# A change to a kernel

A Trainium2 kernel in Tile. Each change is traced through the code before it is run; then its result is given, and at the end why.

## The kernel

This version passes the check below. Parts that the changes do not touch are left out, as marked.

~~~python
from contextlib import ExitStack
import concourse.bass as bass
import concourse.tile as tile
from concourse import mybir
from concourse.masks import make_identity
from concourse._compat import with_exitstack
F32 = mybir.dt.float32
I32 = mybir.dt.int32
AF = mybir.ActivationFunctionType
ALU = mybir.AluOpType
AX = mybir.AxisListType
PSUM = bass.MemoryType.PSUM
P = 128
B, N, C = 4, 1024, 256
NT = N // P
CC = C // P
H, D, L = 16, 16, 64
# ... lines 18 to 22 left out
RSQRT_SEED = float(0x5F3759DF - (1 << 31))
# ... lines 24 to 58 left out
def bcast(ap, axis, n):
    shape = list(ap.shape)
    shape.insert(axis, n)
    return ap.unsqueeze(axis).to_broadcast(shape)
# ... lines 63 to 82 left out
def normal_rows(k, pool, dst, x, mv, root):
    nc = k.nc
    n = dst.shape[1]
# ... lines 86 to 153 left out
def modulated_rows(k, layer, part, sc, w, ps, pool):
# ... lines 155 to 164 left out
    nc.vector.tensor_scalar(sign, g, 0.0, 2.0, ALU.is_ge, ALU.mult)
# ... lines 166 to 176 left out
        for layer, part in ((0, 1), (0, 2), (1, 0), (1, 1), (1, 2)):
# ... lines 178 to 191 left out
def spread_rows(k, pool, layer, part, which, name, b0=0, nb=B):
    t = pool.tile([P, nb, C], F32, tag=name, name=name, bufs=1)
    lo = (3 * which + part) * C
    k.nc.sync.dma_start(t, bcast(k.rows[layer][b0 : b0 + nb, lo : lo + C], 0, P))
    return t
def add_gated(k, b, t, n, value, gate):
    nc = k.nc
    nc.gpsimd.tensor_tensor(value, value, bcast(gate, 1, n), ALU.mult)
# ... lines 200 to 243 left out
def attention0(ctx, k, a, after_rows=lambda b, t, n: None):
# ... lines 245 to 252 left out
    class Spread:
        early, turn = True, 0
        def tile(self, shape, dtype, tag=None, name=None):
            self.turn += 1
            if self.early and self.turn % 4:
                full = ps_s.tile([P, 2, 512], dtype, tag="s", name=name)[:, 0, :]
            else:
                full = ps_m.tile([P, 512], dtype, tag="m", name=name)
            size = 1
            for n in shape[1:]:
                size *= n
            full = full[: shape[0], :size]
            if len(shape) == 2:
                return full
            names = "abc"[: len(shape) - 1]
            return full.rearrange(
                f"p ({' '.join(names)}) -> p {' '.join(names)}", **dict(zip(names, shape[1:]))
            )
    misc = Spread()
    def of_turn(pool, shape, name, turn):
        return pool.tile(shape, F32, tag=f"{name}_{turn}", name=name, bufs=1)
# ... lines 274 to 279 left out
    of_turn(early, [P, N], "qT", 0)
    for o in range(2):
        of_turn(early, [P, N], f"kT{o}", (2 * B - 2) % 3)
    for o in range(2):
        of_turn(early, [P, N], f"kT{o}", (2 * B - 3) % 3)
# ... lines 285 to 287 left out
    vs = [
        pool.tile([P, NT, (H + 1) * (D + 1)], F32, tag=f"v{i}", name=f"v{i}")
# ... lines 290 to 293 left out
    def load_gate():
        nc.sync.dma_start(gate, bcast(k.rows[0][:, GATE * C : GATE * C + C], 0, P))
# ... lines 296 to 301 left out
    for v in vs:
        nc.gpsimd.memset(by_head(v)[:, :, :, D], 1.0)
        nc.gpsimd.memset(by_head(v)[:, :, H, :D], 1.0)
    recs = wp.tile([P, 8 * B, 16], F32, tag="recs", name="recs")
    hTs, ready, turned, wgs = {}, {}, {}, {}
    def keys_and_values(b, hT):
        lat = early.tile([P, N], F32, tag="ln_xn", name="lat")
# ... lines 309 to 318 left out
        for n in range(4):
            g, hf = n // 2, n % 2
            if hf == 0:
                ready[b, g] = [
                    of_turn(kT_pool(2 * b + g), [P, N], f"kT{o}", (2 * b + g) % 3) for o in range(2)
# ... lines 324 to 341 left out
            nc.scalar.copy(
                by_head(vs[b % 2])[:, 2 * n : 2 * n + 2, :H, :D],
                ps[:, 1].rearrange("p (t h d) -> p t h d", h=H, d=D),
            )
            yield 1
    def prepare(b, g):
        if g == 0:
            hT = hTs[b] = early.tile([P, CC, N], F32, tag="hT", name="hT")
# ... lines 350 to 352 left out
        qT = of_turn(qT_pool(2 * b + g), [P, N], "qT", g)
# ... lines 354 to 365 left out
    def scores(b, g, unit):
# ... lines 367 to 378 left out
        for ps in pair:
            pT = work.tile([P, 2, 512], F32, tag="pT", name="pT", bufs=7)
            nc.scalar.activation(pT, ps, AF.Exp, scale=1.0 / L**0.5)
            for _, _, _, c0, _, diagonal in unit:
                if diagonal:
                    nc.gpsimd.affine_select(
                        out=pT[:, :, c0 : c0 + P], in_=pT[:, :, c0 : c0 + P],
                        compare_op=ALU.is_ge, fill=0.0, base=0,
# ... lines 387 to 390 left out
    def finish(b, g, o, qc, po, onT):
        sq = work.tile([P, 16, 32], F32, tag="sq", name="sq", bufs=1)
        nc.vector.transpose(sq.rearrange("p c j -> p (c j)"), po)
        rec = recs[:, 8 * b + 4 * g + 2 * o + qc]
# ... lines 395 to 397 left out
        nc.vector.tensor_tensor(turned[qc][:, :, o], sq[:, :, :D], bcast(rec, 2, D), ALU.mult)
# ... lines 399 to 403 left out
    def gated_weights(b):
        wg = wgs[b] = work.tile([P, CC, C], F32, tag="wg", name="wg", bufs=1)
        nc.gpsimd.tensor_tensor(wg, wo, bcast(gate[:, b], 1, CC), ALU.mult)
# ... lines 407 to 426 left out
    def sums():
        t0 = 0
        for n, (b, g, (us, chunks), upto) in enumerate(PARTS):
            if g == 0 and n < 2 * B:
                onT = work.tile([P, CC, N], F32, tag="onT", name="onT", bufs=1)
# ... lines 432 to 443 left out
                        )
                finish(b, g, o, qc, po, onT)
            if g == 1:
                if b not in wgs:
                    gated_weights(b)
                around.append(project(b, onT, t0, upto))
                after_rows(b, t0, upto - t0)
                t0 = upto % NT
    k.misc = misc
    around.append(prepare(0, 0))
    with k.tc.manual_schedule(engines={mybir.EngineType.DVE}):
        while around:
            k.around.step()
    misc.early = False
    around.append(
        modulation(
            k, (a["wmod0"], a["wmod1"]),
            lambda: k.tc.tile_pool(name="mod", bufs=1, reuse_waits="tile"), misc, load_gate,
        )
    )
    with k.tc.manual_schedule(engines={mybir.EngineType.Pool, mybir.EngineType.DVE}):
        summing = sums()
        wanted = next(summing)
        for i, (n, b, g, u, unit) in enumerate(units):
            if u == 0 and n < 2 * B:
                while not isinstance(ready.get((b, g)), tuple):
                    k.around.step()
                coming = (b, 1) if g == 0 else (b + 1, 0)
                if coming[0] < B:
                    around.insert(0, prepare(*coming))
            while wanted is not None and wanted <= i - 3:
# ... lines 475 to 480 stand in the diff
            pass
        misc.early = True
# ... lines 483 to 488 stand in the diff
    nc.vector.tensor_scalar(recs, recs, 1.0 / SUM_LO, None, ALU.is_le)
    nc.vector.tensor_tensor(good, good, recs, ALU.mult)
    nc.vector.tensor_reduce(count, good, AX.X, ALU.add)
def out_of_bounds(k, pool, psum):
    nc = k.nc
    ones = pool.tile([P, 1], F32, tag="ones", name="ones")
    flag = pool.tile([1, 1], I32, tag="flag", name="flag")
    nc.gpsimd.memset(ones, 1.0)
    good = pool.tile([P, 1], F32, tag="good", name="good")
    nc.vector.tensor_reduce(good, k.good, AX.X, ALU.add)
    ps = psum.tile([1, 1], F32, tag="ps_good", name="ps_good")
    nc.tensor.matmul(ps, lhsT=good, rhs=ones, start=True, stop=True)
    nc.vector.tensor_scalar(flag, ps, float(3 * B * N * H) - 0.5, None, ALU.is_lt)
    return nc.values_load(
        flag[0:1, 0:1], min_val=0, max_val=1,
        skip_runtime_bounds_check_because="the result of a comparison",
    )
def attention0_general(ctx, k, a):
    nc = k.nc
    k.xn_bufs = 1
    wp = ctx.enter_context(k.tc.tile_pool(name="a0_w", bufs=1, reuse_waits="tile"))
    k.work = work = ctx.enter_context(k.tc.tile_pool(name="a0_work", bufs=2, reuse_waits="tile"))
    ps_s = ctx.enter_context(k.tc.tile_pool(name="a0_ps_s", bufs=2, space=PSUM, reuse_waits="tile"))
    ps_t = ctx.enter_context(k.tc.tile_pool(name="a0_ps_t", bufs=2, space=PSUM, reuse_waits="tile"))
    ps_o = ctx.enter_context(k.tc.tile_pool(name="a0_ps_o", bufs=2, space=PSUM, reuse_waits="tile"))
    wq = wp.tile([P, CC, NG * P], F32, tag="wq", name="wq")
    wkd = wp.tile([L, C], F32, tag="wkd", name="wkd")
    wvd = wp.tile([L, C], F32, tag="wvd", name="wvd")
    q2l = wp.tile([L, NG * P], F32, tag="q2l", name="q2l")
    vup = wp.tile([L, C], F32, tag="vup", name="vup")
    wo = wp.tile([P, CC, C], F32, tag="wo", name="wo")
# ... lines 520 to 535 left out
    nc.gpsimd.affine_select(
        out=mask[:, 512 - P :], in_=mask[:, 512 - P :], compare_op=ALU.is_ge, fill=NEG,
# ... lines 538 to 541 left out
    nc.gpsimd.affine_select(
        out=maskT, in_=maskT, compare_op=ALU.is_ge, fill=NEG,
# ... lines 544 to 554 left out
    def prepare(b, g):
        if g == 0:
            hT = batch["hT"] = work.tile([P, CC, N], F32, tag="hT", name="hT", bufs=1)
            layer_norm_T(k, b, hT, 0, ps_t, "t")
            yield
            v = batch["v"] = work.tile([P, NT, H, 32], F32, tag="v", name="v")
# ... lines 561 to 572 left out
        qT = work.tile([P, N], F32, tag="qT", name="qT")
        kT = work.tile([P, N], F32, tag="kT", name="kT")
# ... lines 575 to 621 left out
    def attend(b, g, on):
        qT, kT, v = ready.pop((b, g))
        def scores(qc, kb):
# ... lines 625 to 627 left out
            for pr in range(2):
# ... lines 629 to 635 left out
                if kb * P >= qc * 512:
                    diag = ps[:, :, :P]
                    nc.vector.tensor_tensor(diag, diag, bcast(maskT, 1, 2), ALU.add)
# ... lines 639 to 648 left out
        for qc in range(2):
# ... lines 650 to 667 left out
            for i in range(4):
                nc.vector.tensor_tensor(
                    on[:, 4 * qc + i, g * 64 : (g + 1) * 64].rearrange("p (h d) -> p h d", d=D),
                    pt[:, i, :, :D], bcast(rec[:, i], 2, D), ALU.mult,
# ... lines 672 to 688 left out
                    )
            y = work.tile([P, 2, C], F32, tag="y", name="y")
            nc.scalar.copy(y, py)
            add_gated(k, b, t, 2, y, gate[:, b])
    groups = [(b, g) for b in range(B) for g in range(NG)]
    for _ in prepare(*groups[0]):
        pass
    for n, (b, g) in enumerate(groups):
        if g == 0:
            on = work.tile([P, NT, C], F32, tag="on", name="on", bufs=1)
        coming = prepare(*groups[n + 1]) if n + 1 < len(groups) else iter(())
        for _ in attend(b, g, on):
            for _ in range(4):
                next(coming, None)
        for _ in coming:
            pass
        if g == NG - 1:
            project(b, on)
def first_of_largest(k, pool, logits, name, at):
    nc = k.nc
    _, nt, ne = logits.shape
    top = pool.tile([P, nt], F32, tag=f"top_{name}", name=f"top_{name}")
    nc.vector.tensor_reduce(top, logits, AX.X, ALU.max)
    nc.vector.tensor_tensor(at, logits, bcast(top, 2, ne), ALU.is_equal)
    nc.vector.tensor_tensor(at, at, bcast(k.falling[:, :ne], 1, nt), ALU.mult)
    best = pool.tile([P, nt], F32, tag=f"best_{name}", name=f"best_{name}")
    nc.vector.tensor_reduce(best, at, AX.X, ALU.max)
    nc.vector.tensor_tensor(at, at, bcast(best, 2, ne), ALU.is_equal)
    return top
CAP = B * NT + 1
BLOCKS = tuple((b, 0, NT) for b in range(B - 1)) + ((B - 1, 0, NT // 2), (B - 1, NT // 2, NT // 2))
# ... lines 720 to 727 stand in the diff
    def __init__(self, k, tiles, width, name):
        self.k = k
        self.ap = k.tc.dram_tile((tiles * P, width), F32, name=name)
        self.forget()
    def forget(self):
        self.writes, self.reads = [], []
    def write(self, i, part, apart=()):
        tc = self.k.tc
        for other, _ in self.writes:
            tc.declare_no_dep(i, other, reason="their rows are others")
        for other, theirs in self.reads:
            if theirs in apart:
                tc.declare_no_dep(i, other, reason="rows of tiles that were full before")
        self.writes.append((i, part))
    def read(self, i, part, after):
        tc = self.k.tc
        for other, theirs in self.writes:
            if theirs in after:
                tc.add_manual_dep(
                    i, other.name,
                    mybir.DependencyInfo(mybir.DependencyClass.Sync, mybir.DependencyReason.DATA),
                    reason="rows that it reads",
                )
            else:
                tc.declare_no_dep(i, other, reason="their rows are others")
        self.reads.append((i, part))
class Sorting:
    def __init__(self, k, pool, ne, ns, buffer, fill, turn=LAST):
        nc = k.nc
        self.k, self.ne, self.ns, self.buffer, self.fill = k, ne, ns, buffer, fill
        self.turn = turn
        self.spare = ne * CAP
        self.last = self.spare * P
# ... lines 761 to 767 stand in the diff
            out=self.before, in_=self.before, compare_op=ALU.is_ge, fill=0.0,
            base=-1, pattern=[[1, P]], channel_multiplier=-1,
        )
        self.all = pool.tile([P, P], F32, tag="all", name="all")
        nc.gpsimd.memset(self.all, 1.0)
        self.carry = {}
        for n in {n for _, _, n in BLOCKS}:
            self.carry[n] = pool.tile([P, ne, n + 1], F32, tag=f"carry{n}", name="carry")
            nc.gpsimd.memset(self.carry[n], 1.0)
            nc.gpsimd.memset(self.carry[n][:, :, 0:1], 0.0)
        self.home = pool.tile([P, ne], F32, tag="home", name="home")
        self.rows = pool.tile([P, ne], F32, tag="home_rows", name="home_rows")
        self.numbers = pool.tile([P, max(self.slots)], F32, tag="numbers", name="numbers")
        for dst, step in ((self.home, CAP), (self.rows, CAP * P), (self.numbers, 1)):
            nc.gpsimd.iota(
                dst, pattern=[[step, dst.shape[1]]], base=0, channel_multiplier=0,
                allow_small_or_imprecise_dtypes=True,
            )
        self.pick = pool.tile([P, 2], F32, tag="pick", name="pick")
        nc.gpsimd.iota(
            self.pick[:, 0:1], pattern=[[0, 1]], base=0, channel_multiplier=C,
            allow_small_or_imprecise_dtypes=True,
        )
        past = pool.tile([P, 1], F32, tag="pick_past", name="pick_past")
        nc.vector.tensor_scalar(
            past, self.pick[:, 0:1], float(ne * C), float(-ne * C), ALU.is_ge, ALU.mult
        )
        nc.vector.tensor_tensor(self.pick[:, 0:1], self.pick[:, 0:1], past, ALU.add)
        nc.gpsimd.memset(self.pick[:, 1:2], float(P))
        self.upto = [
            pool.tile([P, ne, n + 1], F32, tag=f"upto{i}", name=f"upto{i}")
            for i, (_, _, n) in enumerate(BLOCKS)
        ]
        self.began = pool.tile([P, ne], F32, tag="began", name="began")
        self.edges = pool.tile([P, 3, ne], F32, tag="edges", name="edges")
        self.lists = {}
    def rank(self, block, sel, pool, index):
        k, nc, ne, ns = self.k, self.k.nc, self.ne, self.ns
        n = BLOCKS[block][2]
        some = sel[:, 0]
        if ns == 2:
            some = pool.tile([P, n, ne], F32, tag="some", name="some")
# ... lines 810 to 813 left out
        ps = k.misc.tile([P, 2, n, ne], F32, tag="m", name="ps_rank")
# ... lines 815 to 819 left out
        count = pool.tile([P, ne, n + 1], F32, tag="count", name="count")
# ... lines 821 to 828 left out
        place = pool.tile([P, n, ne], F32, tag="place", name="place")
# ... lines 830 to 833 left out
        nc.vector.tensor_tensor(sel, sel, bcast(place, 1, ns), ALU.mult)
        rows = pool.tile([P, ns, n], F32, tag="rows", name="rows")
        nc.vector.tensor_reduce(rows, sel, AX.X, ALU.add)
        nc.vector.tensor_scalar(index, rows, 0.0, float(self.last - 1), ALU.max, ALU.min)
        yield 1
    def list(self, part, pool, keep):
        k, nc, ne = self.k, self.k.nc, self.ne
        n, v = self.slots[part], 2 * ne
        edges = self.edges
        bound = pool.tile([P, 2, ne], F32, tag="bound", name="bound")
        whole = pool.tile([P, 2, ne], I32, tag="whole", name="whole")
# ... lines 845 to 847 left out
        nc.vector.tensor_scalar(whole[:, 0], early, float(P - 1), None, ALU.add)
        nc.vector.tensor_scalar(whole[:, 1], late, float((P - 1) * part), None, ALU.add)
# ... lines 850 to 858 left out
        sizes = pool.tile([P, 2, ne], F32, tag="sizes", name="sizes")
        nc.vector.tensor_tensor(sizes, edges[:, 1:], edges[:, :2], ALU.subtract)
        ends = pool.tile([P, 3, 2, ne], F32, tag="ends", name="ends")
        nc.vector.tensor_tensor_scan(
            ends[:, 1].rearrange("p i e -> p (i e)"), self.all[:, :v],
            sizes.rearrange("p i e -> p (i e)"), 0.0, ALU.mult, ALU.add,
        )
        nc.vector.tensor_tensor(ends[:, 0], ends[:, 1], sizes, ALU.subtract)
        nc.vector.scalar_tensor_tensor(
            ends[:, 2], edges[:, :2], float(-self.spare), ends[:, 0], ALU.add, ALU.subtract
        )
        spread = pool.tile([v, 3, v], F32, tag="spread", name="spread")
        nc.vector.tensor_tensor(
            spread, ends[:v].rearrange("p j i e -> p j (i e)"), bcast(k.ident[:v, :v], 1, 3), ALU.mult
        )
        edge = pool.tile([v, 3], F32, tag="edge", name="edge")
        nc.vector.tensor_reduce(edge, spread, AX.X, ALU.add)
        numbers = self.numbers[:v, :n]
        yield 1
        mine = pool.tile([v, 2, n], F32, tag=f"mine{part}", name="mine")
        nc.vector.tensor_scalar(mine[:, 1], numbers, edge[:, 1:2], None, ALU.is_ge)
        nc.vector.scalar_tensor_tensor(
            mine[:, 0], numbers, edge[:, 0:1], mine[:, 1], ALU.is_ge, ALU.subtract
        )
        nc.vector.scalar_tensor_tensor(
            mine[:, 1], numbers, edge[:, 2:3], mine[:, 0], ALU.add, ALU.mult
        )
        yield 0.5
        yield BANK
        ps = k.misc.tile([1, 2, n], F32, tag="m", name="ps_list")
        for i in range(2):
            nc.tensor.matmul(
                ps[:, i], lhsT=self.pick[:v, i : i + 1], rhs=mine[:, i], start=True, stop=True
            )
        offset = keep.tile([1, n], I32, tag=f"offset{part}", name="offset", bufs=1)
        row = keep.tile([1, n], I32, tag=f"row{part}", name="row", bufs=1)
        nc.vector.tensor_scalar(offset, ps[:, 0], float((ne - 1) * C), None, ALU.min)
        nc.vector.tensor_scalar(
# ... lines 897 to 902 stand in the diff
            nc.vector.tensor_scalar(taken, ends[:, 0], -1.0, float(n), ALU.mult, ALU.add)
            nc.vector.tensor_tensor(taken, taken, sizes, ALU.min)
            nc.vector.tensor_scalar(taken, taken, 0.0, None, ALU.max)
# ... lines 906 to 911 stand in the diff
        nc.vector.tensor_scalar(
            at, self.upto[LAST][:1, :, BLOCKS[LAST][2]], 0.0, float(self.last), ALU.max, ALU.min
        )
        for e in range(ne):
            (row,) = self.values(at[:, e : e + 1], [engine], self.last)
            self.buffer.write(
                (queue or nc.sync).dma_start(self.buffer.ap[bass.ds(row, P), :], self.fill).ins,
                1, (0,),
            )
    def values(self, ap, engines, most):
        return self.k.nc.values_load_multi_w_load_instructions(
            ap, engines=engines, min_val=0, max_val=most,
            skip_runtime_bounds_check_because="the minimum with this bound is taken before",
        )[1]
    def offsets(self, part, slots, engines):
        return self.values(
            self.lists[part][0][:1, slots[0] : slots[-1] + 1], engines, (self.ne - 1) * C
        )
    def places(self, part, slots):
        return self.values(
            self.lists[part][1][:1, slots[0] : slots[-1] + 1], [mybir.EngineType.SP], self.last
        )
    def scatter(self, block, rows, index):
        part = int(block >= self.turn)
        i = self.k.nc.gpsimd.indirect_dma_start(
            out=self.buffer.ap, out_offset=bass.IndirectOffsetOnAxis(ap=index, axis=0),
            in_=rows, in_offset=None, bounds_check=self.last - 1, oob_is_err=False,
        ).ins
        self.buffer.write(i, part, (0,) if part else ())
    def load(self, part, dst, slots):
        for n, row in enumerate(self.places(part, slots)):
            i = self.k.nc.sync.dma_start(dst[:, n], self.buffer.ap[bass.ds(row, P), :]).ins
            self.buffer.read(i, part, range(part + 1))
def routed_rows(k, work, b, t0, nt, h, mv, rstd, scale, shift, wr, layer=0):
    nc = k.nc
    tr = work.tile([P, nt, 32], F32, tag="tr", name="tr", bufs=1)
    for q in range(0, nt, 4):
        if layer:
# ... lines 950 to 954 left out
            nc.vector.tensor_tensor(four, four, bcast(scale, 1, 4), ALU.mult)
            yield 1
            nc.gpsimd.tensor_tensor(four, four, bcast(shift, 1, 4), ALU.add)
# ... lines 958 to 1012 left out
class Experts0:
    def __init__(self, k, a):
        self.k, self.a = k, a
        self.index, self.part, self.gain = {}, {}, {}
# ... lines 1017 to 1019 left out
        keep = self.keep = self.kept.enter_context(
            k.tc.tile_pool(name="f0_keep", bufs=1, reuse_waits="tile")
        )
        rt = self.rt = self.routing.enter_context(
            k.tc.tile_pool(name="f0_route", bufs=1, reuse_waits="tile")
        )
        self.work = self.routing.enter_context(
            k.tc.tile_pool(name="f0_rows", bufs=2, reuse_waits="tile")
# ... lines 1028 to 1036 left out
        self.sorting = Sorting(k, rt, E0, 2, k.sorted0, k.fill)
    def route(self, block, root=rsqrt):
        k, rt, keep, sorting = self.k, self.rt, self.keep, self.sorting
# ... lines 1040 to 1047 left out
        nc.gpsimd.iota(
            h[:, :, C], pattern=[[P, nt]], base=b * N + t0 * P, channel_multiplier=1,
# ... lines 1050 to 1053 left out
        nc.vector.tensor_tensor(logits, tr[:, :, :E0], bcast(self.br, 1, nt), ALU.add)
        sel = rt.tile([P, 2, nt, E0], F32, tag="sel", name="sel")
        top = first_of_largest(k, rt, logits, "first", sel[:, 0])
# ... lines 1057 to 1064 left out
        index = keep.tile([P, 2, nt], I32, tag=f"index{block}", name="index")
        yield from sorting.rank(block, sel, rt, index)
        k.around.riders.append(self.send(block, h, index))
        if t0 == 0:
            self.part[b] = keep.tile([P, 2, NT], F32, tag=f"part{b}", name="part")
        part = self.part[b][:, :, t0 : t0 + nt]
# ... lines 1071 to 1079 left out
        mine = yield from sorting.list(which, rt, keep)
        n = sorting.slots[which]
# ... lines 1082 to 1088 left out
        gain = self.gain[which] = keep.tile([P, 2, CC, n], F32, tag=f"gain{which}", name="gain")
        nc.vector.tensor_copy(gain, pt)
        yield 1
    def send(self, block, h, index):
        half = BLOCKS[block][2] // 2
        for s in range(2):
            for ts in (range(half), range(half, 2 * half)):
                if s:
                    ids = h[:, ts[0] : ts[-1] + 1, C]
                    self.k.nc.gpsimd.tensor_scalar(ids, ids, float(B * N), None, ALU.add)
# ... lines 1099 to 1101 left out
    def run(self, second):
# ... lines 1103 to 1109 left out
        ps_x, ps_h, ps_t, ps_o = (
            stack.enter_context(
                k.tc.tile_pool(name=f"f0_ps_{n}", bufs=2, space=PSUM, reuse_waits="tile")
# ... lines 1113 to 1125 left out
        pairs = [
            (part, list(range(g, min(g + 2, n))))
            for part, n in enumerate(sorting.slots) for g in range(0, n, 2)
        ]
        firsts = sorting.slots[0] // 2
        done = (sorting.slots[0] + E0) // 2
        state = [Ctx() for _ in pairs]
        def fetch(p):
            part, slots = pairs[p]
            state[p].xs = xs = work.tile([P, 2, C + 1], F32, tag="xs", name="xs", bufs=5)
            sorting.load(part, xs, slots)
# ... lines 1137 to 1146 left out
        def hidden(p):
            part, slots = pairs[p]
            st, n = state[p], len(slots)
            st.at = sorting.offsets(part, slots, [mybir.EngineType.PE, mybir.EngineType.DVE])
# ... lines 1151 to 1192 left out
        def turn_hidden(p):
            part, slots = pairs[p]
            st, n = state[p], len(slots)
# ... lines 1196 to 1201 left out
            for j, t in enumerate(slots):
# ... lines 1203 to 1207 left out
        def output(p):
# ... lines 1209 to 1217 left out
            for j in range(n):
# ... lines 1219 to 1221 left out
                send_back(k, k.results0, y[:, j], st.ids[:, j : j + 1], 2 * B * N, int(p >= done))
        routing = self.route(LAST, power)
        k.around.tasks.append(routing)
        with k.tc.manual_schedule(engines=ORDERED):
# ... lines 1226 to 1230 left out
            for p in range(len(pairs) + 3):
                if p + AHEAD == firsts:
# ... lines 1233 to 1235 left out
                    back = self.back = self.backs.enter_context(
                        k.tc.tile_pool(name="f0_back", bufs=2, reuse_waits="tile")
# ... lines 1238 to 1262 left out
    def combine(self, b):
        k, work = self.k, self.back
        nc = k.nc
        part = self.part[b]
        both = k.results0.ap.rearrange("(s r) c -> s r c", s=2)
        def fetch(t):
            at = b * N + t * P
            ys = work.tile([P, 2, 2, C], F32, tag="ys", name="ys", bufs=3)
            for s in range(2):
                k.results0.read(
# ... lines 1273 to 1280 left out
        for t in range(0, NT, 2):
# ... lines 1282 to 1294 left out
            nc.gpsimd.tensor_tensor(out, out, bcast(self.gate[:, b], 1, 2), ALU.mult)
# ... lines 1296 to 1304 left out
class Flow:
# ... lines 1306 to 1317 left out
    def start(self, chain):
        first = next(chain, None)
        if first is not None:
            rank = self.RANKS[chain.__name__]
            ready = max(self.now, self.until) + self.LAG + first.lag
            self.live.append(Ctx.of(chain=chain, wanted=first, rank=rank, ready=ready))
# ... lines 1324 to 1394 left out
    def tile(self, shape, dtype, tag=None, name=None):
        got, ap = self.bank()
        self.lent.append(got)
        size = 1
        for n in shape[1:]:
            size *= n
        ap = ap[: shape[0], :size]
        names = "abc"[: len(shape) - 1]
        if len(shape) == 2:
            return ap
        return ap.rearrange(
            f"p ({' '.join(names)}) -> p {' '.join(names)}", **dict(zip(names, shape[1:]))
        )
# ... lines 1408 to 1417 left out
class Second:
# ... lines 1419 to 1421 left out
        self.hT, self.qT, self.kv, self.part, self.stat = {}, {}, {}, {}, {}
        self.ready, self.sent, self.listed = set(), set(), set()
        self.stage = self.chosen = 0
    def room(self):
        k, a, nc = self.k, self.a, self.k.nc
        wp = self.wp = self.weights.enter_context(
            k.tc.tile_pool(name="a1_w", bufs=1, reuse_waits="tile")
# ... lines 1429 to 1443 left out
        for pattern, base, sign in (([-D, P // D], 0, 1), ([D, P // D], D - 1, -1)):
            nc.gpsimd.affine_select(
                out=same, in_=same, compare_op=ALU.is_ge, fill=0.0,
# ... lines 1447 to 1451 left out
    def run(self, experts0):
        k, a, nc = self.k, self.a, self.k.nc
        self.psum = self.stack.enter_context(
            k.tc.tile_pool(name="s_ps", bufs=1, space=PSUM, reuse_waits="tile")
        )
        def pool(stack, name, bufs):
            return stack.enter_context(k.tc.tile_pool(name=name, bufs=bufs, reuse_waits="tile"))
        with k.tc.using_default_side("right"):
            self.keep = pool(self.stack, "f1_keep", 1)
# ... lines 1461 to 1464 left out
        self.recs = self.work.tile([P, 2, B, NT, H], F32, tag="recs", name="recs")
# ... lines 1466 to 1469 left out
        self.gate = spread_rows(k, self.keep, 1, GATE, 1, "gate_f1")
        self.sorting = Sorting(k, self.rt, E1, 1, k.sorted1, k.fill, LAST - 1)
        slots = self.sorting.slots
        self.pairs = [
            (part, list(range(g, min(g + 2, n))))
            for part, n in enumerate(slots) for g in range(0, n, 2)
        ]
        self.done = (slots[0] + E1 + 1) // 2
# ... lines 1478 to 1492 left out
    def combined(self, experts0):
# ... lines 1494 to 1502 left out
        self.f1 = self.left.enter_context(
            k.tc.tile_pool(name="f1_work", bufs=1, reuse_waits="tile")
# ... lines 1505 to 1518 left out
    def norm(self, b):
# ... lines 1520 to 1524 left out
        for q in range(2):
# ... lines 1526 to 1530 left out
            if q == 0:
                self.hT[b] = hT = self.early.tile([P, CC, N], F32, tag="hT", name="hT", bufs=2)
# ... lines 1533 to 1547 left out
    def fronts(self):
        k, nc, flow = self.k, self.k.nc, self.flow
        for b in range(B):
# ... lines 1551 to 1565 left out
            for q in range(2):
                cols = slice(q * 512, (q + 1) * 512)
                for cc in range(CC):
# ... lines 1569 to 1571 left out
                    if q == 0 and cc == 0:
                        qT = self.work.tile([P, CC, N], F32, tag="qT", name="qT")
# ... lines 1574 to 1583 left out
    def cubed(self, dst, ps, pool):
        nc = self.k.nc
        r = pool.tile([P, 512], F32, tag="r", name="r", bufs=3)
        if len(dst.shape) == 3:
            r = r.rearrange("p (i c) -> p i c", i=dst.shape[1])
# ... lines 1589 to 1592 left out
    def keys(self, b, t, tag, ps):
        k, nc, flow = self.k, self.k.nc, self.flow
        HC = H // CC
# ... lines 1596 to 1599 left out
        rk = self.recs[:, 0, b, t : t + 2]
        nc.vector.tensor_reduce(rk, k3.rearrange("p i (h d) -> p i h d", d=D), AX.X, ALU.add)
        nc.vector.reciprocal(rk, rk)
        v = self.early.tile([P, 2, H, D + 1], F32, tag="v", name="v", bufs=3)
        nc.scalar.copy(v[:, :, :, D], rk)
        nc.vector.tensor_tensor(
            v[:, :, :, :D], ps[:, :, C:].rearrange("p i (h d) -> p i h d", d=D), bcast(rk, 3, D),
# ... lines 1607 to 1609 left out
        yield need(P=1.1, when=lambda: t or b == 0 or ("kv", b - 1) in self.ready)
# ... lines 1611 to 1642 left out
    def back(self, b):
        k, nc, flow, work = self.k, self.k.nc, self.flow, self.work
        yield need(G=0.2, take="o")
        o = work.tile([P, CC, N + 2], F32, tag="o", name="o", bufs=2)
        nc.gpsimd.memset(o[:, :, 0:1], 0.0)
        nc.gpsimd.memset(o[:, :, N + 1 : N + 2], 0.0)
# ... lines 1649 to 1651 left out
        for t in range(0, NT, 2):
# ... lines 1653 to 1657 left out
            for i, (_, ps) in enumerate(got):
                ps = ps[:, : CC * (P + H // CC)].rearrange("p (c j) -> p c j", c=CC)
# ... lines 1660 to 1667 left out
    def bias(self, b, added):
# ... lines 1669 to 1672 left out
        for q in range(2):
            yield need(G=2.45)
            xs = k.x[b][:, 4 * q : 4 * q + 4, :]
            nc.gpsimd.tensor_tensor(xs, xs, bcast(bg, 1, 4), ALU.add)
            self.flow.mark(added, -1 - q)
    def mix(self, b, o, turned, added):
# ... lines 1679 to 1681 left out
        nc.gpsimd.tensor_tensor(wg, self.wpr, bcast(self.gate_a[:, b], 1, CC), ALU.mult)
        for q in range(2):
            lo, hi = ((0, 511), (511, N))[q]
            for cc in range(CC):
                first = q == 0 and cc == 0
                yield need(
                    A=0.8, D=1.7, take="y" if first else (), when=lambda: 4 * q + 2 in turned
                )
                if first:
                    y = work.tile([P, CC, N], F32, tag="y", name="y")
                nc.scalar.activation(
                    y[:, cc, lo:hi], o[:, cc, 1 + lo : 1 + hi], AF.Identity,
                    bias=self.db[:, cc, :], scale=self.dw[:, cc, 1:2],
                )
                for j in (0, 2):
                    nc.vector.scalar_tensor_tensor(
                        y[:, cc, lo:hi], o[:, cc, lo + j : hi + j], self.dw[:, cc, j : j + 1],
                        y[:, cc, lo:hi], ALU.mult, ALU.add,
                    )
            if q:
                flow.done("o")
            for t in ((0,), (2, 4, 6))[q]:
                yield need(P=1.9, banks=1)
                tag, ps = flow.bank()
                flow.warm(nc, k.ident, ps)
                ps = ps.rearrange("p (i c) -> p i c", i=2)
                for i in range(2):
                    for cc in range(CC):
                        nc.tensor.matmul(
                            ps[:, i, :], lhsT=y[:, cc, (t + i) * P : (t + i + 1) * P],
                            rhs=wg[:, cc, :], start=cc == 0, stop=cc == CC - 1,
                        )
                flow.start(self.add(b, t, tag, ps, added))
        flow.done("y", "wg")
        if b == B - 1:
            flow.start(self.after())
    def after(self):
        k = self.k
# ... lines 1720 to 1726 stand in the diff
        yield need(D=1.35, take="on")
        on = self.work.tile([P, 2, C], F32, tag="on", name="on", bufs=3)
        for i, ps in enumerate(outs):
            z = self.recs[:, 1, b, t + i].rearrange("p (c h) -> p c h", h=HC)
            nc.vector.reciprocal(z, ps[:, :, P:])
            nc.vector.tensor_tensor(
                on[:, i].rearrange("p (c h d) -> p c h d", c=CC, d=D),
                ps[:, :, :P].rearrange("p c (h d) -> p c h d", d=D), bcast(z, 3, D), ALU.mult,
            )
            flow.give(tags[i])
        yield need(P=0.6, banks=1)
        tag, ps = flow.bank()
        flow.warm(nc, k.ident, ps)
        for cc in range(CC):
            for i in range(2):
                nc.tensor.transpose(
                    ps[:, (2 * cc + i) * P : (2 * cc + i + 1) * P], on[:, i, cc * P : (cc + 1) * P],
                    k.ident,
                )
        flow.done("on")
        yield need(A=0.6)
        nc.scalar.copy(
            o[:, :, 1 + t * P : 1 + (t + 2) * P], ps.rearrange("p (c n) -> p c n", c=CC)
        )
        flow.give(tag)
        flow.mark(turned, t)
    def add(self, b, t, tag, ps, added):
        yield need(D=0.7, when=lambda: -1 - t // 4 in added)
        xs = self.k.x[b][:, t : t + 2, :]
        self.k.nc.vector.tensor_tensor(xs, xs, ps, ALU.add)
        self.flow.give(tag)
        if t in (2, 6):
            self.flow.start(self.block_rows(b, t - 2))
    def block_rows(self, b, t0):
        k, nc, flow, rows = self.k, self.k.nc, self.flow, self.rows
# ... lines 1762 to 1785 left out
        first = t0 == 0 or not whole
        yield need(G=1.4, take="affine" if first else ())
        if first:
# ... lines 1789 to 1794 left out
        nc.gpsimd.iota(
            h[:, :, C].bitcast(I32), pattern=[[P, 4]], base=b * N + t0 * P, channel_multiplier=1
# ... lines 1797 to 1805 left out
        nc.vector.tensor_tensor(four, four, bcast(row.affine[0], 1, 4), ALU.mult)
        last = b == B - 1
        yield need(D=1.22 * last, G=2.25 * (not last))
        (nc.vector if last else nc.gpsimd).tensor_tensor(
            four, four, bcast(row.affine[1], 1, 4), ALU.add
        )
        yield need(P=1.15, banks=2)
# ... lines 1813 to 1824 left out
        yield need(P=0.75, banks=1)
# ... lines 1826 to 1843 left out
    def choose(self, block, row):
        k, nc, rt, keep, flow, sorting = self.k, self.k.nc, self.rt, self.keep, self.flow, self.sorting
# ... lines 1846 to 1848 left out
        nc.vector.tensor_tensor(logits, row.tr[:, :nt, :E1], bcast(self.br, 1, nt), ALU.add)
        sel = rt.tile([P, 1, nt, E1], F32, tag="sel", name="sel")
        top = first_of_largest(k, rt, logits, "first", sel[:, 0])
        ex = rt.tile([P, nt, E1], F32, tag="ex", name="ex")
        nc.vector.tensor_tensor(ex, logits, bcast(top, 2, E1), ALU.subtract)
        nc.scalar.activation(ex, ex, AF.Exp)
        index = keep.tile([P, 1, nt], I32, tag=f"index{block}", name="index")
# ... lines 1856 to 1858 left out
        if t0 == 0:
            self.part[b] = keep.tile([P, NT], F32, tag=f"part{b}", name="part")
        part = self.part[b][:, t0 : t0 + nt]
# ... lines 1862 to 1866 left out
        if block in (LAST - 2, LAST):
            part = int(block == LAST)
            yield from flow.paced(sorting.list(part, rt, keep), D=2.0)
# ... lines 1870 to 1879 left out
    def experts(self):
# ... lines 1881 to 1884 left out
        with k.tc.using_default_side("right"):
            wp = self.front_stack.enter_context(
                k.tc.tile_pool(name="f1_w", bufs=1, reuse_waits="tile")
# ... lines 1888 to 1895 left out
        for i, (part, slots) in enumerate(self.pairs):
# ... lines 1897 to 1901 left out
            flow.start(self.two(i, part, slots))
    def two(self, i, part, slots):
        k, nc, flow, sorting, work = self.k, self.k.nc, self.flow, self.sorting, self.f1
        n = len(slots)
        xs = work.tile([P, 2, C + 1], F32, tag="xs", name="xs", bufs=7)
        sorting.load(part, xs, slots)
        yield need(P=0.75, banks=1, lag=4.0)
# ... lines 1909 to 1918 left out
        yield need(P=2.0, banks=1)
        at = sorting.offsets(part, slots, [mybir.EngineType.PE, mybir.EngineType.DVE])
# ... lines 1921 to 1936 left out
        for j in range(n):
            send_back(
                k, k.results1, y[:, j], xs[:, j, C : C + 1].bitcast(I32), B * N, self.stage
# ... lines 1940 to 1953 left out
    def result(self, b, t):
        k, nc = self.k, self.k.nc
        at = b * N + t * P
        ys = self.f1.tile([P, 2, C], F32, tag="ys", name="ys", bufs=3)
        k.results1.read(
            nc.sync.dma_start(
                ys, k.results1.ap[at : at + 2 * P, :].rearrange("(t p) c -> p t c", p=P)
# ... lines 1961 to 1970 left out
        some.tensor_tensor(ys, ys, bcast(self.gate[:, b], 1, 2), ALU.mult)
# ... lines 1972 to 1978 left out
def attention1_general(ctx, k, a):
# ... lines 1980 to 2001 left out
    nc.gpsimd.affine_select(
        out=same, in_=same, compare_op=ALU.is_ge, fill=0.0,
        base=0, pattern=[[-D, P // D], [0, D]], channel_multiplier=1,
    )
    nc.gpsimd.affine_select(
        out=same, in_=same, compare_op=ALU.is_ge, fill=0.0,
# ... lines 2008 to 2011 left out
    for b in range(B):
        hT = work.tile([P, CC, N], F32, tag="hT", name="hT")
        layer_norm_T(k, b, hT, 1, ps_m, "m")
        q3 = work.tile([P, NT, C], F32, tag="q3", name="q3")
        rq = work.tile([P, NT, H], F32, tag="rq", name="rq")
        pkv = [ps_k.tile([P, P], F32, tag=f"kv{cc}", name=f"ps_kv{cc}") for cc in range(CC)]
        pks = ps_k.tile([P, C], F32, tag="ks", name="ps_ks")
        for t in range(NT):
# ... lines 2020 to 2035 left out
            s = work.tile([P, 2 * H], F32, tag="s", name="s")
            nc.vector.tensor_reduce(s, heads(r), AX.X, ALU.add)
            nc.vector.reciprocal(s, s)
            nc.gpsimd.tensor_tensor(heads(r), heads(r), bcast(s, 2, D), ALU.mult)
# ... lines 2040 to 2044 left out
            rk = work.tile([P, H], F32, tag="rk", name="rk")
# ... lines 2046 to 2048 left out
            nc.vector.tensor_tensor(heads(kt), heads(kt), bcast(rk, 2, D), ALU.mult)
# ... lines 2050 to 2060 left out
        z = work.tile([P, NT, H], F32, tag="z", name="z")
# ... lines 2062 to 2069 left out
        qT = work.tile([P, CC, N], F32, tag="qT", name="qT", bufs=1)
        for q in range(2):
            for i in range(4):
                t = 4 * q + i
                nc.vector.tensor_tensor(
                    heads(q3[:, t, :]), heads(q3[:, t, :]), bcast(z[:, t, :], 2, D), ALU.mult
# ... lines 2076 to 2083 left out
        conv = work.tile([P, CC, N], F32, tag="conv", name="conv")
        for cc in range(CC):
            o = work.tile([P, N + 2], F32, tag="o", name="o")
            nc.gpsimd.memset(o[:, 0:1], 0.0)
            nc.gpsimd.memset(o[:, N + 1 : N + 2], 0.0)
# ... lines 2089 to 2096 left out
            nc.scalar.activation(
                y, o[:, 1 : N + 1], AF.Identity, bias=db[:, cc, :], scale=dw[:, cc, 1:2]
            )
            nc.vector.scalar_tensor_tensor(y, o[:, 0:N], dw[:, cc, 0:1], y, ALU.mult, ALU.add)
            nc.vector.scalar_tensor_tensor(y, o[:, 2 : N + 2], dw[:, cc, 2:3], y, ALU.mult, ALU.add)
        for t in range(0, NT, 2):
# ... lines 2103 to 2110 left out
            nc.vector.tensor_tensor(y, pt, bcast(bpr, 1, 2), ALU.add)
# ... lines 2112 to 2118 left out
def dense_rows(k, wp, work, layer, b, wr, br, ne):
# ... lines 2120 to 2122 left out
        for part, name in ((SCALE, "scale_d"), (SHIFT, "shift_d"))
# ... lines 2124 to 2127 left out
    logits = work.tile([P, NT, ne], F32, tag="logits", name="logits")
    nc.vector.tensor_tensor(logits, tr[:, :, :ne], bcast(br, 1, NT), ALU.add)
# ... lines 2130 to 2138 left out
def dense_pools(ctx, k, n):
    def pool(name, bufs, **space):
        return ctx.enter_context(
            k.tc.tile_pool(name=f"d{n}_{name}", bufs=bufs, reuse_waits="tile", **space)
# ... lines 2143 to 2154 left out
def experts0_general(ctx, k, a):
# ... lines 2156 to 2176 left out
    for b in range(B):
        h, logits = dense_rows(k, wp, work, 0, b, wr, br, E0)
        sel = work.tile([P, 2, NT, E0], F32, tag="sel", name="sel")
        top = first_of_largest(k, work, logits, "first", sel[:, 0])
# ... lines 2181 to 2186 left out
        part = work.tile([P, 2, NT], F32, tag="part", name="part")
# ... lines 2188 to 2190 left out
        for s in range(2):
            nc.vector.tensor_tensor(sel[:, s], sel[:, s], bcast(part[:, s], 2, E0), ALU.mult)
# ... lines 2193 to 2240 left out
def experts1_general(ctx, k, a, out):
# ... lines 2242 to 2252 left out
    for b in range(B):
        h, logits = dense_rows(k, wp, work, 1, b, wr, br, E1)
        sel = work.tile([P, NT, E1], F32, tag="sel", name="sel")
        top = first_of_largest(k, work, logits, "first", sel)
        ex = work.tile([P, NT, E1], F32, tag="ex", name="ex")
        nc.vector.tensor_tensor(ex, logits, bcast(top, 2, E1), ALU.subtract)
        nc.scalar.activation(ex, ex, AF.Exp)
        part = work.tile([P, NT], F32, tag="part", name="part")
        nc.vector.tensor_reduce(part, ex, AX.X, ALU.add)
        nc.vector.reciprocal(part, part)
        nc.vector.tensor_tensor(sel, sel, bcast(part, 2, E1), ALU.mult)
        acc = work.tile([P, NT, C], F32, tag="acc", name="acc")
        for t in range(NT):
            xT = dense_columns(k, work, ps_t, h, t)
            for e in range(0, E1, 2):
                cols = slice(e * C, (e + 2) * C)
                ph = ps_h.tile([P, 2 * C], F32, tag="h", name="ps_h")
                for cc in range(CC):
                    nc.tensor.matmul(
                        ph, lhsT=xT[:, cc], rhs=we[:, cc, cols], start=cc == 0, stop=cc == CC - 1
                    )
                y = work.tile([P, 2, C], F32, tag="y", name="y")
                nc.vector.tensor_tensor(y.rearrange("p j c -> p (j c)"), ph, be[:, cols], ALU.add)
                gathered(nc, acc, y, sel, t, e)
        for t in range(0, NT, 4):
            add_gated(k, b, t, 4, acc[:, t : t + 4], gate[:, b])
            nc.sync.dma_start(
                out[b, t * P : (t + 4) * P, :].rearrange("(t p) c -> p t c", p=P),
                k.x[b][:, t : t + 4],
            )
@with_exitstack
def two_layers(ctx: ExitStack, tc: tile.TileContext, a: dict, out: bass.AP):
    nc = tc.nc
    k = Ctx()
    k.tc, k.nc = tc, nc
    keep = ctx.enter_context(tc.tile_pool(name="keep", bufs=1, reuse_waits="tile"))
# ... lines 2289 to 2295 stand in the diff
    nc.gpsimd.memset(k.halves, -0.5)
    k.falling = keep.tile([P, E0], F32, tag="falling", name="falling")
    nc.gpsimd.iota(
        k.falling, pattern=[[-1, E0]], base=E0, channel_multiplier=0,
        allow_small_or_imprecise_dtypes=True,
    )
    def load_x(b):
        nc.sync.dma_start(k.x[b], a["x"][b].rearrange("(t p) c -> p t c", p=P))
    k.fill = keep.tile([P, C + 1], F32, tag="fill", name="fill")
    nc.gpsimd.memset(k.fill[:, :C], 0.0)
    nc.gpsimd.memset(k.fill[:, C:], 1.0e9)
    k.sorted0 = Rows(k, E0 * CAP + 1, C + 1, "sorted0")
    k.results0 = Rows(k, 2 * B * NT, C, "results0")
    k.sorted1 = Rows(k, E1 * CAP + 1, C + 1, "sorted1")
    k.results1 = Rows(k, B * NT, C, "results1")
    def layers():
        k.around = Around()
        experts0 = Experts0(k, a)
        def after_rows(*rows):
            block = BLOCKS.index(rows)
            if block < LAST:
                k.around.tasks.append(experts0.route(block))
        with ExitStack() as s, tc.using_default_side("right"):
            attention0(s, k, a, after_rows)
        second = Second(k, a, out)
        experts0.run(second)
        second.run(experts0)
    def layers_general():
        for stage, rest in (
            (attention0_general, ()), (experts0_general, ()),
            (attention1_general, ()), (experts1_general, (out,)),
# ... lines 2327 to 2330 left out
    k.sc = [silu(k, keep, a[f"c{i}"], f"sc{i}") for i in range(2)]
    with tc.tile_pool(name="mod", bufs=1, reuse_waits="tile") as pool, tc.tile_pool(
# ... lines 2333 to 2340 left out
    nc.sync.dma_start(k.sorted0.ap[E0 * CAP * P :, :], k.fill)
    nc.sync.dma_start(k.sorted1.ap[E1 * CAP * P :, :], k.fill)
    layers()
    with tc.tile_pool(name="check", bufs=1, reuse_waits="tile") as pool, tc.tile_pool(
# ... lines 2345 to 2351 left out
def _layout(i):
    import numpy as np
    def chunks(m):
        return np.swapaxes(m.reshape(CC, P, *m.shape[1:]), 0, 1)
    def padded(m):
        full = np.zeros((H, 32, *m.shape[2:]), m.dtype)
        full[:, :D] = m
        return full.reshape(H * 32, *m.shape[2:])
    def wide(m):
        return np.pad(m, ((0, 0), (0, 32 - m.shape[1])))
    i = {name: np.asarray(v) for name, v in i.items()}
    a = {
        "x": i["L0_attn_hidden_states"],
        "wq": chunks(i["L0_attn_Wq"].T),
        "wqp": chunks(padded(i["L0_attn_Wq"].reshape(H, D, C)).T),
        "wkvd": chunks(np.concatenate([i["L0_attn_Wk_down"], i["L0_attn_Wv_down"]]).T),
        "ups": np.concatenate(
            [
                i["L0_attn_q_to_latent"].reshape(H * D, L).T,
# ... lines 2371 to 2401 left out
def kernel(**inputs):
# ... lines 2403 to 2406 left out
    for name, v in _layout(inputs).items():
        arrays[f"in_{name}_dram"] = v
        args[name] = nc.dram_tensor(
            f"in_{name}_dram", v.shape, mybir.dt.from_np(v.dtype), kind="ExternalInput"
        ).ap()
    out = nc.dram_tensor("out_dram", (B, N, C), F32, kind="ExternalOutput").ap()
# ... lines 2413 to 2416 left out
~~~

## The check

Each version is built for the chip and then run in the instruction-level simulator with its race detector on. The run must end, and the outputs must be finite and agree with the reference within bounds. A version can fail by a data race, a semaphore race, a deadlock, NaN or inf, wrong values, a read of memory that it has not written, or a refusal by the build. The simulator fills memory that was never written with NaN and refuses most reads of bytes that still belong to an earlier tile. Tile gives a tile its slot at its first write; tiles of one tag take their slots in the order in which the code first writes them, while other ready work may be reordered; a deadlock over slots is found when the kernel is built.

## Change 1, to the kernel above

~~~diff
--- before.py
+++ after.py
@@ -475,6 +475,8 @@
                 wanted = next(summing, None)
             exps[n, u] = scores(b, g, unit)
             late = b == B - 1
+            if b == 1 and u == g == 0:
+                blank_results(k)
             k.around.step(1.6 if late else 1.3, 1)
             k.around.ride(2 if late and i % 2 == 0 else 0)
         for _ in summing:
@@ -483,6 +485,13 @@
         k.around.drain()
     recs = recs.rearrange("p n i -> p (n i)")
     count_within(k, work.tile([P, 8 * B * 16], F32, tag="sq", name="good", bufs=1), recs, k.good[:, 0:1])
+def blank_results(k):
+    k.nc.gpsimd.memset(k.fill[:, :C], 0.0)
+    for rows in (k.results0.ap, k.results1.ap):
+        for r in range(0, rows.shape[0], NT * P):
+            k.nc.sync.dma_start(
+                rows[r : r + NT * P].rearrange("(t p) c -> p t c", p=P), bcast(k.fill[:, :C], 1, NT)
+            )
 def count_within(k, good, recs, count):
     nc = k.nc
     nc.vector.tensor_scalar(good, recs, 1.0 / SUM_HI, None, ALU.is_ge)
@@ -720,8 +729,8 @@
 LAST = len(BLOCKS) - 1
 AHEAD = 5
 ORDERED = {getattr(mybir.EngineType, e) for e in ("PE", "DVE", "Activation", "SP")}
-def most_tiles(rows, ne):
-    return (rows + ne * (P - 1)) // P
+def usual_tiles(rows, ne):
+    return int(rows / P + ne / 2 + 2 * (ne / 12) ** 0.5)
 def sure_tiles(rows, ne):
     return -(-(rows - ne * (P - 1)) // P)
 class Rows:
@@ -761,7 +770,7 @@
         rows = NT * P * ns
         behind = sum(n for _, _, n in BLOCKS[turn:]) * P * ns
         self.first = sure_tiles(B * rows - behind, ne) // 2 * 2
-        self.slots = (self.first, most_tiles(B * rows, ne) - self.first)
+        self.slots = (self.first, usual_tiles(B * rows, ne) - self.first)
         self.before = pool.tile([P, P], F32, tag="before", name="before")
         nc.gpsimd.memset(self.before, 1.0)
         nc.gpsimd.affine_select(
@@ -897,6 +906,8 @@
             row, ps[:, 1], float(self.last), float(self.last), ALU.add, ALU.min
         )
         self.lists[part] = offset, row
+        if part:
+            self.within(ends[:, 1, 1, ne - 1 :], n)
         yield 0.5
         if part == 0:
             taken = pool.tile([P, 2, ne], F32, tag="taken", name="taken")
@@ -906,6 +917,11 @@
             nc.vector.tensor_tensor(self.began, taken[:, 0], taken[:, 1], ALU.add)
             nc.vector.tensor_tensor(self.began, self.began, self.home, ALU.add)
         return mine[:, 0]
+    def within(self, taken, n):
+        self.k.nc.vector.tensor_scalar(
+            self.k.good[:, self.ns : self.ns + 1], taken, n + 0.5, -float(4 * B * N * H),
+            ALU.is_ge, ALU.mult,
+        )
     def blanks(self, pool, queue=None, engine=mybir.EngineType.SP):
         nc, ne = self.k.nc, self.ne
         at = pool.tile([1, ne], I32, tag="blanks", name="blanks")
@@ -1720,7 +1736,7 @@
         good = self.work.tile([P, 2 * B * NT * H], F32, tag="y", name="good")
         recs = self.recs.rearrange("p i b t h -> p (i b t h)")
         yield need(D=5.0, when=lambda: "w" in self.ready)
-        count_within(k, good, recs, k.good[:, 1:2])
+        count_within(k, good, recs, k.good[:, 3:4])
     def turn(self, b, t, tags, outs, o, turned):
         k, nc, flow = self.k, self.k.nc, self.flow
         HC = H // CC
@@ -2289,7 +2305,7 @@
     k.modT = [keep.tile([P, 4, B], F32, tag=f"modT{i}", name=f"modT{i}") for i in range(2)]
     k.rows = [tc.dram_tile((B, 6 * C), F32, name=f"rows{i}") for i in range(2)]
     k.x = [keep.tile([P, NT, C], F32, tag=f"x{b}", name=f"x{b}") for b in range(B)]
-    k.good = keep.tile([P, 2], F32, tag="good", name="good")
+    k.good = keep.tile([P, 4], F32, tag="good", name="good")
     k.ident = keep.tile([P, P], F32, tag="ident", name="ident")
     make_identity(nc, k.ident)
     k.halves = keep.tile([P, NT], F32, tag="halves", name="halves")
~~~

### Trace

1. The hunks, in order.
- a. `attention0`: calls `blank_results(k)` once, at b=1, g=0, u=0.
- b. New `blank_results`: a Pool memset of `k.fill[:, :C]`, then SP DMAs from `k.fill` into the DRAM tiles `results0` and `results1`.
- c. `most_tiles` becomes `usual_tiles`, a smaller count.
- d. `self.slots[1]` uses it; this sizes `numbers`, `mine1`, `ps_list`, `offset1`, `row1`, `gain1` and the pairs.
- e. `list` calls `within` for part 1.
- f. `within` writes `k.good[:, ns : ns + 1]` on DVE.
- g. The count in `after` moves from column 1 to column 3.
- h. `k.good` grows from [P, 2] to [P, 4].

2. Shapes of the blanking DMAs. `results0` has 2·4·8 = 64 tiles, 8192 rows of 256 floats; `results1` has 4096 rows. The step `NT * P` is 1024, so r runs 0, 1024, …, 7168 (8 DMAs) and 0, …, 3072 (4 DMAs). The last slices end at 8192 and 4096, in bounds. The destination view is [128, 8, 256] and names each element once. The source `bcast(k.fill[:, :C], 1, NT)` is [128, 8, 256] with step 0 in the middle dim. The Trainium skill, "DMA: Bandwidth & Descriptors", allows a source to repeat and forbids it only for a destination. No cast is involved, so the SP queue is legal. Each engine gets 64 runs of 1 KiB, far below 65,535.

3. Does the second memset of `k.fill[:, :C]` race? Earlier readers are `nc.sync.dma_start(k.sorted0.ap[E0 * CAP * P :, :], k.fill)` and its twin for `sorted1`. Later readers are the twelve new DMAs and `blanks`. All name the pool tile `fill`, so Tile draws write-after-read and read-after-write edges. The waivers in `Rows.write` join a DMA only to other DMAs in `self.writes` and `self.reads`, never to this memset. On the Pool queue the neighbours are `affine_select` on `pT`, a different tile. For its data the memset follows only the first memset of these bytes and the two DMAs issued before `layers()`, and inside `manual_schedule` it follows only Pool instructions written before it; none of these waits on the memset, so no cycle forms. Its effect is to hold the blanking DMAs back until batch 1.

4. Are the blanking writes ordered against later accesses of `results0` and `results1`? They bypass `Rows.write`, so they are in neither `self.writes` nor `self.reads`. The loops `for other, _ in self.writes: tc.declare_no_dep(...)` and the `else` branch in `read` therefore never waive them. The default edges on the DRAM tile remain: each `send_back` scatter and each read in `combine` or `result` follows the blanking. A subtler worry: scatter 1 follows the blank, scatter 2 is declared independent of scatter 1, and might lose its edge to the blank if only the last writer were kept. The same shape exists for `sorted0`, whose spare tile is written by a plain `dma_start` before the `Rows` scatters, and the printed lines waive only pairs inside the lists. The body of `send_back` is left out. On the printed lines no waiver names a blanking DMA.

5. Could the blanking overwrite real results? `experts0.run(second)` and `second.run(experts0)` are traced after `attention0` returns, so every scatter is later in program order than the blank at b=1. Zeros land first.

6. Who writes each column of `k.good` before `tensor_reduce(good, k.good, AX.X, ALU.add)`?
- Column 0: `count_within` at the end of `attention0`.
- Column 1: `within` of `Sorting(k, rt, E0, 2, ...)` would be `ns = 2`, so that one writes column 2; column 1 comes from `Sorting(k, self.rt, E1, 1, ...)` with `ns = 1`.
- Column 3: `count_within` in `after`.
Part 1 is listed for layer 1 at `block == LAST` in `choose`; for layer 0, `sorting.list(which, ...)` must serve part 1, because `pairs` loads from `self.lists[1]`. All four columns are written, over all 128 partitions, since `ends[:, 1, 1, ne - 1 :]` is [P, 1] and was written by the scan over `ends[:, 1]`.

7. The operands of `within`: one SBUF input, two immediates, `is_ge` then `mult`, output in SBUF. This is a plain DVE `tensor_scalar`. Its read of `ends` is tracked on the pool tile, so no later `ends` tile takes the slot before it. The DVE neighbours write `row` and `offset`, other tiles.

8. The threshold. `3 * B * N * H` = 196608. Column 0 counts 128 × 512 = 65536; column 3 counts 128 × 1024 = 131072; the sum is 196608, which matches the constant. With no overflow columns 1 and 2 hold -0.0, the total stays 196608 and the flag is 0. With overflow each partition adds -262144, the total goes negative, and `is_lt` gives 1.

9. The new slot counts. E0 and E1 are in lines left out; trial values show the arithmetic. For E0 = 8 and 8192 rows: old (8192 + 1016) // 128 = 71, new int(64 + 4 + 1.63) = 69. For E1 = 8 and 4096 rows: old 39, new int(32 + 4 + 1.63) = 37. The first part, layer 0: behind = 4·128·2 = 1024, sure_tiles(7168, 8) = ceil(6152/128) = 49, so first = 48 and slots = (48, 21). Layer 1: behind = 8·128 = 1024, ceil(2056/128) = 17, first = 16, slots = (16, 21). Both second parts stay positive; every tile sized by them shrinks, so space is no concern. An odd count is handled by `min(g + 2, n)`.

10. Do the `done` indices still fall inside the pairs? With the trial values, layer 0 has `done` = (48 + 8) // 2 = 28 of 24 + 11 = 35 pairs; layer 1 has (16 + 9) // 2 = 12 of 8 + 11 = 19. In general slots[1] exceeds ne by about 8 − 1 + ne/2 + ne/2 − ne plus the margin, so the pair count stays above `done`. The lines that consume `done` are mostly left out.

11. What happens on overflow? The scan total `ends[1, 1, ne-1]` is the number of tiles part 1 needs. If it exceeds n, some tiles are never processed and their result rows are never scattered. `combine` and `result` then read the zeros of step 2, so nothing unwritten or NaN is read, and the flag of step 8 is set. The branch on the flag is in lines left out; `layers_general` exists as the fallback and writes `out` itself. The margin is two standard deviations of the summed rounding, so overflow is unlikely for one fixed input.

12. Weighing. No printed line yields a certain fault: all columns of `k.good` are written, the threshold agrees, and the DMAs are legal and in bounds. The riskiest new access is the blanking write against the later scatters into `results0` and `results1`; it is closed by the waiver loops running only over `self.writes` and `self.reads`, which never hold a blanking DMA. A race there ranks first among residual risks, a build refusal or scheduling deadlock from the changed pair counts second. The version is expected to pass.

Verdict before the run: it passes the check (chance of passing: 80 in 100).

### Result

The version passed the check. It also gave the right result on a Trainium2 chip.

## Why change 1 passed

A near version produced NaN or inf:

~~~text
NonfiniteError: results0_82 has 3072 nan elements, 4.6875%
~~~

From that version to this one:

~~~diff
--- before.py
+++ after.py
@@ -476,4 +476,6 @@
             exps[n, u] = scores(b, g, unit)
             late = b == B - 1
+            if b == 1 and u == g == 0:
+                blank_results(k)
             k.around.step(1.6 if late else 1.3, 1)
             k.around.ride(2 if late and i % 2 == 0 else 0)
@@ -484,4 +486,11 @@
     recs = recs.rearrange("p n i -> p (n i)")
     count_within(k, work.tile([P, 8 * B * 16], F32, tag="sq", name="good", bufs=1), recs, k.good[:, 0:1])
+def blank_results(k):
+    k.nc.gpsimd.memset(k.fill[:, :C], 0.0)
+    for rows in (k.results0.ap, k.results1.ap):
+        for r in range(0, rows.shape[0], NT * P):
+            k.nc.sync.dma_start(
+                rows[r : r + NT * P].rearrange("(t p) c -> p t c", p=P), bcast(k.fill[:, :C], 1, NT)
+            )
 def count_within(k, good, recs, count):
     nc = k.nc
@@ -722,5 +731,5 @@
 ORDERED = {getattr(mybir.EngineType, e) for e in ("PE", "DVE", "Activation", "SP")}
 def usual_tiles(rows, ne):
-    return int(rows / P + (8 if ne == 16 else 3))
+    return int(rows / P + ne / 2 + 2 * (ne / 12) ** 0.5)
 def sure_tiles(rows, ne):
     return -(-(rows - ne * (P - 1)) // P)
~~~

The risk is the shorter tile list. With `usual_tiles` below the worst case, an input can need more tiles than `self.slots[1]`. Those rows are never scattered back, yet `combine` reads every row of `results0`.

The near version's message fits this. 3072 NaN at 4.6875% is a view of 65536 elements, 256 rows of 256, likely one of the two reads (`for s in range(2)`) of a `fetch` in `combine`; 3072 / 256 is 12 rows. The simulator fills unwritten memory with NaN, and the check fails on NaN met on the way, before `out_of_bounds` can use the flag from `within`.

Two things differ. If layer 0 is the `ne == 16` case (likely; `E0` is not printed), the count for 8192 rows rises from 64 + 8 = 72 to int(64 + 8 + 2.31) = 74. And `blank_results` writes all 8192 and 4096 rows with zeros before any `send_back` scatter, so a skipped row reads as finite. These DMAs bypass `Rows.write`, so the `declare_no_dep` loops over `self.writes` never waive their edges.

The rule comes from the code and the message: every row that is read must have been written. Whether 74 tiles suffice for this input is not shown, and neither edit was run alone.

The trace in hindsight. The forecast was right. Step 11 named the risk on which the near version failed: on overflow the unscattered rows read as zeros. The runs do not show whether the zeros or the larger count decided the pass. Steps 4 and 6 closed ordering and the `k.good` columns.

Step 9, "every tile sized by them shrinks": layer 0's `numbers` is sized by `max(self.slots)` and stays 48 on the trial values.

Step 10, "about 8 − 1 + ne/2 + ne/2 − ne plus the margin" gives 8.6; the trial excess is 21 − 8 = 13.

Steps 9 and 10 rested on a guessed `E0` of 8, likely 16. Steps 4 and 11 rested on left-out lines: `send_back` and the branch on the flag. The pass settles step 12's race, refusal and deadlock doubts for the check; whether the list overflowed stays open.

To carry over. When a worst-case tile count is cut to a typical one behind an overflow flag, find the later reads of rows that a skipped tile leaves unwritten, and check that an ordered write fills them first; a flag tested at the end does not stop NaN on the way.
